# A change to a kernel

A Trainium2 kernel in raw Bass for eight cores. Each change is traced through the code before it is run; then its result is given, and at the end why.

## The inputs

From the reference program:

~~~python
kernel_name = 'mk_seq_postln_d2_jaxref_r8_5086c0'
~~~

The reference program's inputs, by name, type and shape, before any split over the cores:

~~~text
L0_attn_x: float32 [16, 256, 128]
L0_attn_log_A: float32 [128, 32]
L0_attn_B_w: float32 [32, 128]
L0_attn_B_b: float32 [32]
L0_attn_C_w: float32 [32, 128]
L0_attn_C_b: float32 [32]
L0_attn_D_skip: float32 [128]
L0_attn_dt_w: float32 [128, 128]
L0_attn_dt_b: float32 [128]
L0_ffn_w_freq_real: float32 [128, 128]
L0_ffn_w_freq_imag: float32 [128, 128]
L0_ffn_bias: float32 [128]
L1_attn_xk: float32 [4, 128, 128]
L1_attn_xv: float32 [4, 128, 128]
L1_attn_time_decay: float32 [128, 1]
L1_attn_time_first: float32 [128, 1]
L1_attn_time_mix_k: float32 [1, 1, 128]
L1_attn_time_mix_v: float32 [1, 1, 128]
L1_attn_time_mix_r: float32 [1, 1, 128]
L1_attn_Wk: float32 [128, 128]
L1_attn_Wv: float32 [128, 128]
L1_attn_Wr: float32 [128, 128]
L1_attn_Wo: float32 [128, 128]
L1_ffn_w_gate: float32 [352, 128]
L1_ffn_w_up: float32 [352, 128]
L1_ffn_w_down: float32 [128, 352]
~~~

## The kernel

This version passes the check below. Parts that the changes do not touch are left out, as marked.

~~~python
from contextlib import ExitStack
import numpy as np
import concourse.bass as bass
from concourse import mybir
F32 = mybir.dt.float32
BF16 = mybir.dt.bfloat16
ALU = mybir.AluOpType
ACT = mybir.ActivationFunctionType
AX = mybir.AxisListType
CORES = 8
P = 128
BATCH, SEQ = 16, 256
NSEQ = BATCH // CORES
T = NSEQ * SEQ
NT = T // P
TPS = SEQ // P
NST = 32
DL = P // NST
NG = P // DL
QD = P // 32
FF = 352
FCH = [(0, 128), (128, 128), (256, 96)]
NFT = len(FCH)
QB = 16
WGU = 2 * NFT * P
WQN = WGU + FF
LN_EPS = 1e-5
LN_SCALE = P ** -0.5
LN_SHIFT = (LN_EPS / P) ** 0.5
K_CLAMP, K_EPS = 60.0, 1e-8
X_STEPS = 7
SQ_SCALE = (2.0 ** 22 / 6.0) ** 0.5
SQ_BASE = 171.0 * 2.0 ** 15
TIE_DOWN = 1.0 + 2.0 ** -22
VEC_QUOTIENTS = (3,)
W_HALF, W_QUARTER = WQN // 2, WQN // 4
W_GRIDS = {7: 0, 8: 1, 13: 2, 15: 3}
W_SUMS = {14: 0, 16: 1, 17: 2, 18: 3}
W_DIFFS = {19: 0, 24: 1, 26: 2, 28: 3}
(V_DTB, V_BB, V_CB, V_D, V_DECAY, V_FIRST, V_MK, V_MV, V_MR, V_BIAS, V_LOGA) = range(11)
NV = V_LOGA + NG
F_DT = NV
F_ID4 = F_DT + P
F_S0 = F_ID4 + 32
F_BC = F_S0 + QD * DL
F_X = F_BC + 2 * NST
F_RED = F_X + T
F_ID = F_RED + 60
F_END = F_ID + P
F_SECOND = F_X + SEQ
(W_FR, W_FI, W_COS, W_SIN, W_NSIN, W_K, W_V, W_R, W_O, W_CEN, W_G) = range(11)
NW = W_CEN + 1
(C_LAM0, C_FIRST, C_LAM, C_EPS, C_D1, C_1MK, C_1MV, C_1MR) = range(8)
NGL = NG // QD
NF, NM = 2, 6
NB, NH = 4, 8
ITEMS = [((g, g + 1), s) for s in range(NSEQ) for g in range(0, NG, 2)]
NI = len(ITEMS)
N0 = NI // NSEQ
BATCHES = [[i, i + 1] for i in range(0, NI - 2, 2)] + [[NI - 2], [NI - 1]]
BATCH_OF = [b for b, items in enumerate(BATCHES) for _ in items]
B0 = BATCH_OF[N0 - 1] + 1
RED_LAG = 5
VEC_READS = (NI - 1,)
READ_COUNT = [sum(j not in VEC_READS for j in range(i + 1)) for i in range(NI)]
READ_COUNT_V = [sum(j in VEC_READS for j in range(i + 1)) for i in range(NI)]
DT_BANK, U_BANK = (0, 1), (2, 3, 4)
Y_BANK = (5, 6)
NU_BANK = len(U_BANK)
Z_BANK, B_BC, C_BC = 1, 7, 4
PREP_BANK = 7
UNITS = [(0, 0, TPS)] + [(1, t, 1) for t in range(TPS)]
NU = len(UNITS)
TILES_TO = [s * TPS + t0 + n for s, t0, n in UNITS]
UNIT_OF = [u for u, (_, _, n) in enumerate(UNITS) for _ in range(n)]
A_BANK, B_BANK = (7, 0, 2), (4, 1, 3)
V_BANK = (Y_BANK[0], Y_BANK[1], Y_BANK[0])
WG_BANK, WU_BANK, WD_BANK = B_BANK[1], B_BANK[2], A_BANK[0]
G_BANK, UP_BANK = (7, 4, 0, 2), (5, 6, 1, 3)
def build(nc, first_in, mats, wq_in, out):
    with ExitStack() as ctx:
        def sb(name, shape, dt=F32):
            return ctx.enter_context(nc.sbuf_tensor(name, shape, dt))
        def sem(name):
            return ctx.enter_context(nc.semaphore(name))
        def sems(name, n=NU):
            return [sem(f"{name}{i}") for i in range(n)]
        first = sb("first", [P, F_END])
        vec, w_dt, id4, w_bc = first[:, 0:NV], first[:, F_DT:F_DT + P], first[:, F_ID4:F_S0], first[:, F_BC:F_X]
        id_first = first[:, F_S0:F_BC]
        xt, red, ident = first[:, F_X:F_RED], first[:, F_RED:F_ID], first[:, F_ID:F_END]
# ... lines 92 to 132 left out
        def both(name, shape, dt=F32):
            return [sb(f"{name}{s}", shape, dt) for s in range(NSEQ)]
# ... lines 135 to 154 left out
        x3 = both("x3", [P, SEQ])
        xn = both("xn", [P, SEQ])
        xg = both("xg", [P, SEQ], BF16)
        xq = both("xq", [P, SEQ])
        xam = both("xam", [P, SEQ // QB])
        xsc = both("xsc", [P, SEQ // QB])
        xri = both("xri", [P, SEQ // QB])
        xqT = both("xqT", [P, SEQ])
        def tiles(name, shape, dt=F32):
            return [sb(f"{name}{t}", shape, dt) for t in range(NT)]
        hg = tiles("hg", [P, FF])
        hv = tiles("hv", [P, FF])
# ... lines 167 to 171 left out
        hqT = tiles("hqT", [P, len(FCH) * P])
# ... lines 173 to 175 left out
        bank = [ctx.enter_context(nc.psum_tensor(f"bank{i}", [P, T], F32)) for i in range(8)]
# ... lines 177 to 196 left out
        k_min = sem("key_clamped"); kc_ok = sem("key_exp"); kce_ok = sem("key_first")
        kv_ok = sem("key_value"); kve_ok = sem("key_value_first"); sk_ok = sem("key_scan")
        skv_ok = sem("key_value_scan"); wk_ok = sem("denominator"); wkv_ok = sem("numerator"); wkv0_ok = sem("numerator_vector"); o10_ok = sem("gated_numerator_vector")
        rec_ok = sem("denominator_inverse"); rec_half = sem("denominator_inverse_half"); th_ok = sem("gate_tanh"); o1_ok = sem("gated_numerator")
        oT_ok = sem("time_mix"); z3_mm = sem("time_mix_rows")
        sq3 = sem("norm3_squares"); rs3 = sem("norm3_rstd"); x3_ok = sem("x3_rows")
        xq_v = sems("x_quant_vector"); xg_ok = sems("x_grid"); hgrid_ok = sems("h_grid", NT); xq_tr = sem("x_quant_transposed"); xqT_ok = sem("x_quant_out")
        gu_mm = sems("gate_up", NT); hg_ok = sems("silu", NT); h_v = sems("h_quant_vector", NT)
        h_q = sems("h_quotient", NT); h_s = sems("h_scaled_back", NT); h_tr = sems("h_transposed", NT); hqT_ok = sems("h_transposed_out", NT)
        z4_mm = sems("ffn_rows", NT); sq4 = sems("norm4_squares", NT); rs4_ok = sems("norm4_rstd", NT)
        yo_ok = sems("out_rows", NT)
        def blocks(a):
            return a.rearrange("p (b e) -> p b e", e=QB)
        def spread(s):
            return s.unsqueeze(2).to_broadcast([P, s.shape[1], QB])
        def seqs(a):
            return a.rearrange("p (s t) -> p s t", s=NSEQ)
        def tile(a, i):
            return a[:, i * P:(i + 1) * P]
        def cols(u):
            _, t0, n = UNITS[u]
            return slice(t0 * P, (t0 + n) * P)
        def tiles_of(u):
            _, t0, n = UNITS[u]
            return range(t0, t0 + n)
        def seq_cols(s):
            return slice(s * SEQ, (s + 1) * SEQ)
        def slots(a, i):
            return a[:, seq_cols(ITEMS[i][1])].unsqueeze(1).to_broadcast([P, 2, SEQ])
        def x_quotient(u):
            c = cols(u)
            return bank[B_BANK[u]][:, 0:c.stop - c.start]
        def h_on_grid(t):
            return bank[UP_BANK[t]][:, 0:FF]
        def h_quotient(t):
            return h_on_grid(t) if t in VEC_QUOTIENTS else hn[t][:, :]
        block = ctx.enter_context(nc.Block())
        prepared = {}
        @block.sync
        def _(sp):
            sp.dma_start(first[:, 0:F_SECOND], first_in[:, 0:F_SECOND]).then_inc(s_first, 16)
            sp.dma_start(first[:, F_SECOND:], first_in[:, F_SECOND:]).then_inc(s_second, 16)
            sp.dma_start(wq[:, :], wq_in).then_inc(s_wq, 16)
            sp.dma_start(mat[:, W_FR:NW, :], mats[:, W_FR:NW, :]).then_inc(s_late, 16)
            for s in range(NSEQ):
                for j, (dt_done, u_done, n) in enumerate(((hi_dt, hi_u, 1), (hi_dt, hi_u, 2), (lo_dt, lo_u, 2))):
                    sp.wait_ge(dt_done, 2 * s + n)
                    sp.wait_ge(u_done, 2 * s + n)
                    for q in range(QD):
                        sp.dma_start(du3[32 * j:32 * j + 32, :, q, seq_cols(s)],
                                     part[32 * q:32 * q + 32, :, j, seq_cols(s)]).then_inc(moved, 16)
            for t in range(NT):
                sp.wait_ge(yo_ok[t], 1)
                sp.dma_start(out[t * P:(t + 1) * P, :], yo[t][:, :]).then_inc(s_out, 16)
            sp.wait_ge(s_out, 16 * NT)
        @block.gpsimd
        def _(pool):
            nc.gpsimd.memset(nhalf[:, :], -0.5).then_inc(g_prep, 1)
            nc.gpsimd.memset(shift[:, :], LN_SHIFT).then_inc(shift_ok, 1)
            nc.gpsimd.memset(base[:, :], SQ_BASE).then_inc(base_ok, 1)
            nc.gpsimd.memset(zeros[:, :], 0.0).then_inc(g_prep, 1)
            for s in range(NSEQ):
# ... lines 259 to 268 left out
            def lowest(s):
                c = seq_cols(s)
                for k, (hi, lo) in enumerate(((hi_dt, lo_dt), (hi_u, lo_u))):
                    pool.wait_ge(hi, 2 * s + 2)
                    pool.wait_ge(lo, 2 * s + 1)
                    nc.gpsimd.tensor_tensor(part[:, k, 2, c], rest[:, k, c], part[:, k, 1, c], ALU.subtract).then_inc(lo, 1)
            lowest(0)
            pool.wait_ge(c_ok, 1)
            def second_rest():
                c = seq_cols(1)
                for k, (whole, hi, lo) in enumerate(((dtt, hi_dt, lo_dt), (uu, hi_u, lo_u))):
                    pool.wait_ge(hi, 3)
                    nc.gpsimd.tensor_tensor(rest[:, k, c], whole[:, c], part[:, k, 0, c], ALU.subtract).then_inc(lo, 1)
            def second_dt_u():
                c = seq_cols(1)
                pool.wait_ge(sp_pos, 2)
                pool.wait_ge(sp_abs, 6)
                nc.gpsimd.tensor_tensor(dtt[:, c], pos[:, c], neg[:, c], ALU.add).then_inc(dt_ok, 1)
                pool.wait_ge(dt_ok, 2)
                pool.wait_ge(s_second, 16)
                nc.gpsimd.tensor_tensor(uu[:, c], dtt[:, c], xt[:, c], ALU.mult).then_inc(u_ok, 1)
            def read(i):
                if i == N0:
                    pool.wait_ge(c_ok, 2)
                pool.wait_ge(state_ok, i + 1)
                if i >= NH:
                    pool.wait_ge(red_ok, BATCH_OF[i - NH] + 1)
                nc.gpsimd.tensor_tensor(seqs(pp[i % NH][:, :]), seqs(hh[i % NH][:, :]), slots(crep, i),
                                        ALU.mult).then_inc(read_g, 1)
            def rsqrt(i, u, squares, done):
                s, t0, n = UNITS[u]
                w = slice(t0, t0 + n)
                pool.wait_ge(squares, TILES_TO[u])
                nc.gpsimd.tensor_tensor(rstd[s][:, i, w], ss[s][:, i, w], nhalf[:, w], ALU.pow).then_inc(done, 1)
            def numerator(u):
                s, c = UNITS[u][0], cols(u)
                pool.wait_ge(kve_ok, u + 1)
                pool.wait_ge(skv_ok, u + 1)
                nc.gpsimd.tensor_tensor(wkv[s][:, c], kve[s][:, c], skv[s][:, c], ALU.add).then_inc(wkv_ok, 1)
            def gated(u):
                s, c = UNITS[u][0], cols(u)
                pool.wait_ge(wkv_ok, u)
                pool.wait_ge(th_ok, 2 * u + 2)
                nc.gpsimd.tensor_tensor(o1[s][:, c], th[s][:, c], wkv[s][:, c], ALU.mult).then_inc(o1_ok, 1)
            def normalise_h(t):
                pool.wait_ge(h_v[t], 4)
                nc.gpsimd.tensor_tensor(blocks(hn[t][:, :]), blocks(hv[t][:, :]), spread(hri[t][:, :]),
                                        ALU.mult).then_inc(h_q[t], 1)
            def requantise_h(t):
                pool.wait_ge(h_v[t], 6)
                nc.gpsimd.tensor_tensor(blocks(hv[t][:, :]), blocks(hn[t][:, :]), spread(hsc[t][:, :]),
                                        ALU.mult).then_inc(h_s[t], 1)
            def weights_on_grid(q):
                c = slice(q * W_QUARTER, (q + 1) * W_QUARTER)
                pool.wait_ge(w_grid, 3 + q // 2)
                nc.gpsimd.tensor_tensor(wn[:, c], wn[:, c], wgrid[:, c], ALU.add).then_inc(w_pool, 1)
            def weights_rounded(q):
                c = slice(q * W_QUARTER, (q + 1) * W_QUARTER)
                pool.wait_ge(w_pool, 2 + q)
                nc.gpsimd.tensor_tensor(wn[:, c], wgrid[:, c], wn[:, c], ALU.subtract).then_inc(w_pool, 1)
            def back_on_scales(begin, end):
                c, b = slice(begin, end), slice(begin // QB, end // QB)
                pool.wait_ge(w_pool, 9)
                nc.gpsimd.tensor_tensor(blocks(wq[:, c]), blocks(wn[:, c]), spread(wsc[:, b]), ALU.mult).then_inc(w_pool, 1)
            def rsqrt4(t):
                pool.wait_ge(sq4[t], 1)
                nc.gpsimd.tensor_tensor(rs4[t][:, :], ss4[t][:, :], nhalf[:, 0:1], ALU.pow).then_inc(rs4_ok[t], 1)
# ... lines 336 to 377 left out
        def _(act):
            def step(ins, name):
                prepared[name] = len(prepared) + 1
                ins.then_inc(a_prep, 1)
# ... lines 382 to 384 left out
            def softplus(s):
                c = seq_cols(s)
                z = bank[PREP_BANK if s else Z_BANK][:, 0:SEQ]
                act.wait_ge(z_mm, s + 1)
                nc.scalar.activation(neg[:, c], z, ACT.Abs, bias=vec[:, V_DTB:V_DTB + 1]).then_inc(sp_abs, 1)
                act.wait_ge(sp_abs, 3 * s + 1)
                nc.scalar.activation(neg[:, c], neg[:, c], ACT.Exp, scale=-1.0).then_inc(sp_abs, 1)
                act.wait_ge(sp_abs, 3 * s + 2)
                nc.scalar.activation(neg[:, c], neg[:, c], ACT.Ln, bias=1.0).then_inc(sp_abs, 1)
# ... lines 394 to 396 left out
            def decay(i):
                act.wait_ge(dt_sp, i + 1)
                if i >= NB:
                    act.wait_ge(state_ok, i - NB + 1)
                a, dt = seqs(av[i % NB][:, :]), seqs(bank[DT_BANK[i % 2]][:, :])
                for k, g in enumerate(ITEMS[i][0]):
                    ins = nc.scalar.activation(a[:, k, 1:SEQ], dt[:, k, 1:SEQ], ACT.Exp, scale=asc[:, g:g + 1])
                ins.then_inc(decay_ok, 1)
            def split_high(s):
                c = seq_cols(s)
                act.wait_ge(dt_ok, s + 1)
                nc.scalar.activation(part[:, 0, 0, c], dtt[:, c], ACT.Copy).then_inc(hi_dt, 1)
                act.wait_ge(u_ok, s + 1)
                nc.scalar.activation(part[:, 1, 0, c], uu[:, c], ACT.Copy).then_inc(hi_u, 1)
            def split_middle(s):
                c = seq_cols(s)
                act.wait_ge(lo_dt, 2 * s + 1)
                nc.scalar.activation(part[:, 0, 1, c], rest[:, 0, c], ACT.Copy).then_inc(hi_dt, 1)
                act.wait_ge(lo_u, 2 * s + 1)
                nc.scalar.activation(part[:, 1, 1, c], rest[:, 1, c], ACT.Copy).then_inc(hi_u, 1)
            def first_c():
                act.wait_ge(c_mm, 1)
                nc.scalar.activation(crep[:, seq_cols(0)], bank[C_BC][:, 0:SEQ], ACT.Identity,
                                     bias=vec[:, V_CB:V_CB + 1]).then_inc(c_ok, 1)
            def second_b_c():
                c = seq_cols(1)
                act.wait_ge(c_mm, 2)
                nc.scalar.activation(brep[:, c], bank[PREP_BANK][:, 0:SEQ], ACT.Identity,
                                     bias=vec[:, V_BB:V_BB + 1]).then_inc(b_ok, 1)
                nc.scalar.activation(crep[:, c], bank[PREP_BANK][:, SEQ:T], ACT.Identity,
                                     bias=vec[:, V_CB:V_CB + 1]).then_inc(c_ok, 1)
# ... lines 428 to 471 left out
            def weights_grid(step_no):
                h = step_no % 2
                c = slice(h * W_HALF, (h + 1) * W_HALF)
                if step_no < 2:
                    act.wait_ge(w_pool, 1)
                    nc.scalar.activation(wgrid[:, c], wn[:, c], ACT.Square, scale=SQ_SCALE).then_inc(w_grid, 1)
                else:
                    act.wait_ge(w_grid, 1 + h)
                    act.wait_ge(base_ok, 1)
                    nc.scalar.activation(wgrid[:, c], wgrid[:, c], ACT.Identity, bias=base[:, :]).then_inc(w_grid, 1)
            def gate_weights():
                act.wait_ge(p_prep, 5)
                step(nc.scalar.activation(wgT[:, :], bank[WG_BANK][:, 0:FF], ACT.Copy, scale=TIE_DOWN ** -2), 'wgT')
            def up_weights():
                act.wait_ge(p_prep, 6)
                step(nc.scalar.activation(wuT[:, :], bank[WU_BANK][:, 0:FF], ACT.Copy, scale=TIE_DOWN ** -2), 'wuT')
            def down_weights():
                act.wait_ge(p_prep, 7)
                for j, (_, n) in enumerate(FCH):
                    step(nc.scalar.activation(wdT[0:n, j, :], bank[WD_BANK][0:n, j * P:(j + 1) * P], ACT.Copy,
                                              scale=TIE_DOWN ** -2), f'wdT {j}')
            def y_out(u):
                s, c = UNITS[u][0], cols(u)
                act.wait_ge(red_ok, (B0, len(BATCHES))[s])
                nc.scalar.activation(yT[s][:, c], bank[Y_BANK[s]][:, c], ACT.Copy).then_inc(y_sb, 1)
            def squares(i, u, src, done):
                s = UNITS[u][0]
                for k, t in enumerate(tiles_of(u)):
                    nc.scalar.activation(squared[:, i, s, t, :], src(k, t), ACT.Square, scale=LN_SCALE, bias=shift[:, :],
                                         accum_out=ss[s][:, i, t:t + 1]).then_inc(done, 1)
            def squares1(u):
                act.wait_ge(l1_mm, u + 1)
                squares(0, u, lambda k, t: bank[A_BANK[u]][:, 2 * k * P:(2 * k + 1) * P], sq1)
            def squares2(u):
                act.wait_ge(zc_ok, TILES_TO[u])
                squares(1, u, lambda k, t: zc[UNITS[u][0]][:, t, :], sq2)
            def x2_rows(u):
                s = UNITS[u][0]
                act.wait_ge(rs2, u + 1)
                for t in tiles_of(u):
                    nc.scalar.activation(x2[s][:, t, :], zc[s][:, t, :], ACT.Copy, scale=rstd[s][:, 1, t:t + 1]).then_inc(x2_ok, 1)
            def x2_out(u):
                s, c = UNITS[u][0], cols(u)
                act.wait_ge(x2_tr, u + 1)
                nc.scalar.activation(x2T[s][:, c.start + 1:c.stop + 1], bank[A_BANK[u]][:, 0:c.stop - c.start],
                                     ACT.Copy).then_inc(x2T_ok, 1)
            def key(u):
                s, c = UNITS[u][0], cols(u)
                act.wait_ge(k_min, u + 1)
                nc.scalar.activation(kc[s][:, c], kc[s][:, c], ACT.Exp).then_inc(kc_ok, 1)
            def key_first(u):
                s, c = UNITS[u][0], cols(u)
                act.wait_ge(kc_ok, u + 1)
                nc.scalar.activation(kce[s][:, c], kc[s][:, c], ACT.Identity, bias=cst[:, C_EPS:C_EPS + 1],
                                     scale=cst[:, C_FIRST:C_FIRST + 1]).then_inc(kce_ok, 1)
            def gate(u):
                s, c = UNITS[u][0], cols(u)
                act.wait_ge(r_mm, u + 1)
                nc.scalar.activation(th[s][:, c], bank[B_BANK[u]][:, 0:c.stop - c.start], ACT.Tanh, scale=0.5).then_inc(th_ok, 1)
                act.wait_ge(th_ok, 2 * u + 1)
                nc.scalar.activation(th[s][:, c], th[s][:, c], ACT.Identity, bias=1.0).then_inc(th_ok, 1)
            def key_value_first(u):
                s, c = UNITS[u][0], cols(u)
                act.wait_ge(kv_ok, u + 1)
                nc.scalar.activation(kve[s][:, c], kv[s][:, c], ACT.Copy, scale=cst[:, C_FIRST:C_FIRST + 1]).then_inc(kve_ok, 1)
            def squares3(u):
                act.wait_ge(z3_mm, u + 1)
                squares(2, u, lambda k, t: tile(bank[A_BANK[u]][:, :], k), sq3)
            def x3_rows(u):
                s = UNITS[u][0]
                act.wait_ge(rs3, u + 1)
                for k, t in enumerate(tiles_of(u)):
                    nc.scalar.activation(tile(x3[s][:, :], t), tile(bank[A_BANK[u]][:, :], k), ACT.Copy,
                                         scale=rstd[s][:, 2, t:t + 1]).then_inc(x3_ok, 1)
            def x_grid(u):
                s, c = UNITS[u][0], cols(u)
                act.wait_ge(xq_v[u], 4)
                nc.scalar.activation(xg[s][:, c], x_quotient(u), ACT.Square, scale=SQ_SCALE).then_inc(xg_ok[u], 1)
            def h_grid(t):
                act.wait_ge(h_q[t], 1)
                nc.scalar.activation(hgrid[t][:, :], h_quotient(t), ACT.Square, scale=SQ_SCALE).then_inc(hgrid_ok[t], 1)
            def xq_out(u):
                s, c = UNITS[u][0], cols(u)
                act.wait_ge(xq_tr, u + 1)
                nc.scalar.activation(xqT[s][:, c], bank[B_BANK[u]][:, SEQ:SEQ + c.stop - c.start], ACT.Copy).then_inc(xqT_ok, 1)
            def silu(t):
                act.wait_ge(gu_mm[t], 1)
                nc.scalar.activation(hg[t][:, :], bank[G_BANK[t]][:, 0:FF], ACT.Silu).then_inc(hg_ok[t], 1)
            def h_out(t):
                act.wait_ge(h_tr[t], 1)
                nc.scalar.activation(hqT[t][:, 0:2 * P], bank[UP_BANK[t]][:, 0:2 * P], ACT.Copy).then_inc(hqT_ok[t], 1)
                nc.scalar.activation(hqT[t][0:96, 2 * P:3 * P], bank[UP_BANK[t]][0:96, 2 * P:3 * P], ACT.Copy).then_inc(hqT_ok[t], 1)
            def squares4(t):
                s, i = divmod(t, TPS)
                act.wait_ge(z4_mm[t], 1)
                nc.scalar.activation(squared[:, 3, s, i, :], bank[G_BANK[t]][:, 0:P], ACT.Square, scale=LN_SCALE, bias=shift[:, :],
                                     accum_out=ss4[t][:, :]).then_inc(sq4[t], 1)
            def out_rows(t):
                act.wait_ge(rs4_ok[t], 1)
                nc.scalar.activation(yo[t][:, :], bank[G_BANK[t]][:, 0:P], ACT.Copy, scale=rs4[t][:, :]).then_inc(yo_ok[t], 1)
            act.wait_ge(shift_ok, 1)
            split_high(0)
# ... lines 574 to 619 left out
            key(2)
            key_first(2)
            key_value_first(2)
            gate(2)
            x3_rows(0)
            squares3(1)
            nc.scalar.preload_act_table_set("silu_and_others")
            x3_rows(1)
            squares3(2)
            x_grid(0)
            x3_rows(2)
            xq_out(0)
            x_grid(1)
            x_grid(2)
            silu(0)
            silu(1)
            xq_out(1)
            silu(2)
            h_grid(0)
            xq_out(2)
            h_grid(1)
            silu(3)
            h_out(0)
            h_grid(2)
            h_out(1)
            h_grid(3)
# ... lines 646 to 656 left out
        def _(dve):
# ... lines 658 to 662 left out
            def positive(s):
                c = seq_cols(s)
                dve.wait_ge(sp_abs, 3 * s + 1)
                nc.vector.tensor_scalar(pos[:, c], bank[PREP_BANK if s else Z_BANK][:, 0:SEQ], vec[:, V_DTB:V_DTB + 1], 0.0,
                                        ALU.add, ALU.max).then_inc(sp_pos, 1)
            def first_b():
                c = seq_cols(0)
                dve.wait_ge(b_mm, 1)
                nc.vector.tensor_scalar(brep[:, c], bank[B_BC][:, 0:SEQ], vec[:, V_BB:V_BB + 1], None,
                                        ALU.add).then_inc(b_ok, 1)
            def first_rest(k, whole, hi, lo):
                c = seq_cols(0)
                dve.wait_ge(hi, 1)
                nc.vector.tensor_tensor(rest[:, k, c], whole[:, c], part[:, k, 0, c], ALU.subtract).then_inc(lo, 1)
            def selectors_by_part():
                dve.wait_ge(s_second, 16)
                for j in range((NM - NF) // 2):
                    nc.vector.tensor_copy(selp[:, j, :, :, :], ident.rearrange("p (q d) -> p q d", q=QD)
                                          [:, :, DL * (j + 1):DL * (j + 2)].unsqueeze(3)
                                          .to_broadcast([P, QD, DL, NST])).then_inc(selp_v, 1)
            def first_dt_u():
                c = seq_cols(0)
                dve.wait_ge(sp_pos, 1)
                dve.wait_ge(sp_abs, 3)
                nc.vector.tensor_tensor(dtt[:, c], pos[:, c], neg[:, c], ALU.add).then_inc(dt_ok, 1)
                dve.wait_ge(dt_ok, 1)
                nc.vector.tensor_tensor(uu[:, c], dtt[:, c], xt[:, c], ALU.mult).then_inc(u_ok, 1)
            def weight_scales():
                dve.wait_ge(s_wq, 16)
                nc.vector.tensor_reduce(wam[:, :], blocks(wq[:, :]), AX.X, ALU.max,
                                        apply_absolute_value=True).then_inc(w_steps, 1)
                dve.wait_ge(w_steps, 1)
                nc.vector.tensor_scalar(wsc[:, :], wam[:, :], TIE_DOWN / 6.0, TIE_DOWN * 1e-12, ALU.mult, ALU.max).then_inc(w_steps, 1)
                dve.wait_ge(w_steps, 2)
                nc.vector.reciprocal(wri[:, :], wsc[:, :]).then_inc(w_steps, 1)
# ... lines 698 to 703 left out
            def drive(i):
                if i == 0:
                    dve.wait_ge(b_ok, 1)
                if i == N0:
                    dve.wait_ge(b_ok, 2)
                dve.wait_ge(u_sp, i + 1)
                driven = seqs(bank[U_BANK[i % NU_BANK]][:, :])
                nc.vector.tensor_tensor(driven, driven, slots(brep, i), ALU.mult).then_inc(drive_ok, 1)
            def scan(i):
                dve.wait_ge(drive_ok, i + 1)
                dve.wait_ge(decay_ok, i + 1)
                if i >= NH:
                    dve.wait_ge(read_g, READ_COUNT[i - NH])
                nc.vector.tensor_tensor_scan(hh[i % NH][:, :], av[i % NB][:, :], bank[U_BANK[i % NU_BANK]][:, :], 0.0,
                                             ALU.mult, ALU.add).then_inc(state_ok, 1)
            def read(i):
                dve.wait_ge(state_ok, i + 1)
                dve.wait_ge(c_ok, 1 if i < N0 else 2)
                if i >= NH:
                    dve.wait_ge(red_ok, BATCH_OF[i - NH] + 1)
                nc.vector.tensor_tensor(seqs(pp[i % NH][:, :]), seqs(hh[i % NH][:, :]), slots(crep, i),
                                        ALU.mult).then_inc(read_v, 1)
            def fourier_rows(u):
                s = UNITS[u][0]
                dve.wait_ge(rs1, u + 1)
                for k, t in enumerate(tiles_of(u)):
                    nc.vector.scalar_tensor_tensor(zc[s][:, t, :], bank[A_BANK[u]][:, (2 * k + 1) * P:(2 * k + 2) * P],
                                                   rstd[s][:, 0, t:t + 1], cb_rep[:, :], ALU.mult, ALU.add).then_inc(zc_ok, 1)
            def clamp(u):
                s, c = UNITS[u][0], cols(u)
                dve.wait_ge(k_mm, u + 1)
                nc.vector.tensor_scalar(kc[s][:, c], bank[A_BANK[u]][:, 0:c.stop - c.start], K_CLAMP, None,
                                        ALU.min).then_inc(k_min, 1)
            def decayed_sum(u, total, values, done):
                s, c = UNITS[u][0], cols(u)
                start = 0.0
                if c.start:
                    dve.wait_ge(done, u)
                    start = total[s][:, c.start:c.start + 1]
                nc.vector.tensor_tensor_scan(total[s][:, c.start + 1:c.stop + 1], lam_row[:, c], values[s][:, c], start,
                                             ALU.mult, ALU.add).then_inc(done, 1)
            def key_scan(u):
                dve.wait_ge(kc_ok, u + 1)
                decayed_sum(u, sk, kc, sk_ok)
            def key_value(u):
                s, c = UNITS[u][0], cols(u)
                dve.wait_ge(kc_ok, u + 1)
                dve.wait_ge(v_mm, u + 1)
                nc.vector.tensor_tensor(kv[s][:, c], kc[s][:, c], bank[V_BANK[u]][:, 0:c.stop - c.start],
                                        ALU.mult).then_inc(kv_ok, 1)
            def key_value_scan(u):
                dve.wait_ge(kv_ok, u + 1)
                decayed_sum(u, skv, kv, skv_ok)
            def denominator(u):
                s, c = UNITS[u][0], cols(u)
                dve.wait_ge(kce_ok, u + 1)
                dve.wait_ge(sk_ok, u + 1)
                nc.vector.tensor_tensor(wk[s][:, c], kce[s][:, c], sk[s][:, c], ALU.add).then_inc(wk_ok, 1)
            def first_half_inverse():
                dve.wait_ge(wk_ok, 1)
                nc.vector.reciprocal(rec[0][:, 0:P], wk[0][:, 0:P]).then_inc(rec_half, 1)
            def inverse(u):
                s, c = UNITS[u][0], cols(u) if u else slice(P, SEQ)
                dve.wait_ge(wk_ok, u + 1)
                nc.vector.reciprocal(rec[s][:, c], wk[s][:, c]).then_inc(rec_ok, 1)
            def first_numerator():
                dve.wait_ge(kve_ok, 1)
                dve.wait_ge(skv_ok, 1)
                nc.vector.tensor_tensor(wkv[0][:, :], kve[0][:, :], skv[0][:, 0:SEQ], ALU.add).then_inc(wkv0_ok, 1)
            def first_gated():
                dve.wait_ge(wkv0_ok, 1)
                dve.wait_ge(th_ok, 2)
                nc.vector.tensor_tensor(o1[0][:, :], th[0][:, :], wkv[0][:, :], ALU.mult).then_inc(o10_ok, 1)
            def time_mix(u):
                s, c = UNITS[u][0], cols(u)
                dve.wait_ge(rec_ok, u + 1)
                if u == 0:
                    dve.wait_ge(rec_half, 1)
                    dve.wait_ge(o10_ok, 1)
                else:
                    dve.wait_ge(o1_ok, u)
                nc.vector.tensor_tensor(oT[s][:, c], o1[s][:, c], rec[s][:, c], ALU.mult).then_inc(oT_ok, 1)
            def quantise_x(u, begin, end):
                s, c = UNITS[u][0], cols(u)
                b = slice(c.start // QB, c.stop // QB)
                for step in range(begin, end):
                    if step == 0:
                        dve.wait_ge(x3_ok, TILES_TO[u])
                    else:
                        dve.wait_ge(xq_v[u], step)
                    if step == 0:
                        ins = nc.vector.tensor_reduce(xam[s][:, b], blocks(x3[s][:, c]), AX.X, ALU.max,
                                                      apply_absolute_value=True)
                    if step == 1:
                        ins = nc.vector.tensor_scalar(xsc[s][:, b], xam[s][:, b], TIE_DOWN / 6.0, TIE_DOWN * 1e-12, ALU.mult, ALU.max)
                    if step == 2:
                        ins = nc.vector.reciprocal(xri[s][:, b], xsc[s][:, b])
                    if step == 3:
                        ins = nc.vector.tensor_tensor(blocks(x_quotient(u)), blocks(x3[s][:, c]), spread(xri[s][:, b]), ALU.mult)
                    if step == 4:
                        dve.wait_ge(xg_ok[u], 1)
                        ins = nc.vector.scalar_tensor_tensor(x_quotient(u), xg[s][:, c], SQ_BASE, x_quotient(u), ALU.add, ALU.add)
                    if step == 5:
                        ins = nc.vector.scalar_tensor_tensor(xn[s][:, c], xg[s][:, c], SQ_BASE, x_quotient(u), ALU.add, ALU.subtract)
                    if step == 6:
                        ins = nc.vector.tensor_tensor(blocks(xq[s][:, c]), blocks(xn[s][:, c]), spread(xsc[s][:, b]), ALU.mult)
                    ins.then_inc(xq_v[u], 1)
            def hidden(t, begin, end):
                for step in range(begin, end):
                    if step == 0:
                        dve.wait_ge(hg_ok[t], 1)
                        ins = nc.vector.tensor_tensor(hv[t][:, :], hg[t][:, :], bank[UP_BANK[t]][:, 0:FF], ALU.mult)
                    else:
                        dve.wait_ge(h_v[t], step)
                    if step == 1:
                        ins = nc.vector.tensor_reduce(ham[t][:, :], blocks(hv[t][:, :]), AX.X, ALU.max,
                                                      apply_absolute_value=True)
                    if step == 2:
                        ins = nc.vector.tensor_scalar(hsc[t][:, :], ham[t][:, :], TIE_DOWN / 6.0, TIE_DOWN * 1e-12, ALU.mult, ALU.max)
                    if step == 3:
                        ins = nc.vector.reciprocal(hri[t][:, :], hsc[t][:, :])
                    ins.then_inc(h_v[t], 1)
            def quotient_h(t):
                dve.wait_ge(h_v[t], 4)
                nc.vector.tensor_tensor(blocks(h_quotient(t)), blocks(hv[t][:, :]), spread(hri[t][:, :]),
                                        ALU.mult).then_inc(h_q[t], 1)
            def round_h(t):
                dve.wait_ge(hgrid_ok[t], 1)
                nc.vector.scalar_tensor_tensor(h_on_grid(t), hgrid[t][:, :], SQ_BASE, h_quotient(t), ALU.add,
                                               ALU.add).then_inc(h_v[t], 1)
                dve.wait_ge(h_v[t], 5)
                nc.vector.scalar_tensor_tensor(hn[t][:, :], hgrid[t][:, :], SQ_BASE, h_on_grid(t), ALU.add,
                                               ALU.subtract).then_inc(h_v[t], 1)
            def rescale_h(t):
                dve.wait_ge(h_v[t], 6)
                nc.vector.tensor_tensor(blocks(hv[t][:, :]), blocks(hn[t][:, :]), spread(hsc[t][:, :]),
                                        ALU.mult).then_inc(h_s[t], 1)
            dve.wait_ge(g_prep, 2 + 3 * NSEQ + NB)
            drive(0)
            scan(0)
            weight_scales()
            drive(1)
            for i in range(1, NI):
                if i + 1 < NI:
# ... lines 848 to 881 left out
            time_mix(1)
            inverse(2)
            time_mix(2)
            quantise_x(0, 0, 4)
            quantise_x(0, 4, X_STEPS)
            quantise_x(1, 0, 4)
            quantise_x(2, 0, 2)
            quantise_x(1, 4, 5)
            quantise_x(2, 2, 3)
            quantise_x(1, 5, 6)
            quantise_x(2, 3, 4)
            quantise_x(1, 6, X_STEPS)
            quantise_x(2, 4, X_STEPS)
            hidden(0, 0, 4)
            hidden(1, 0, 4)
            round_h(0)
            hidden(2, 0, 4)
            round_h(1)
            hidden(3, 0, 4)
            quotient_h(3)
            round_h(2)
            round_h(3)
            rescale_h(3)
        @block.tensor
        def _(pe):
            def mm(o, lhsT, rhs, start=True, stop=True, **kw):
                return nc.tensor.matmul(o, lhsT, rhs, start=start, stop=stop, **kw)
            pe.wait_ge(idle_ok, 1)
            for _ in range(14):
                mm(bank[Y_BANK[0]][:, 0:SEQ], idle[:, 0:P], idle[:, 0:SEQ])
# ... lines 912 to 959 left out
            def skip(s):
                pe.wait_ge(a_prep, prepared['diag'])
                pe.wait_ge(s_second, 16)
                mm(bank[Y_BANK[s]][:, 0:SEQ], diag[:, :], xt[:, s * SEQ:(s + 1) * SEQ], True, False,
                   skip_group_check=True)
# ... lines 965 to 978 left out
            def second_dt():
                pe.wait_ge(s_second, 16)
                pe.wait_ge(b_ok, 1)
                mm(bank[PREP_BANK][:, 0:SEQ], w_dt, xt[:, seq_cols(1)]).then_inc(z_mm, 1)
            def second_b_c():
                pe.wait_ge(sp_abs, 4)
                pe.wait_ge(sp_pos, 2)
                mm(bank[PREP_BANK][:, 0:SEQ], w_b, xt[:, seq_cols(1)]).then_inc(b_mm, 1)
                mm(bank[PREP_BANK][:, SEQ:T], w_c, xt[:, seq_cols(1)]).then_inc(c_mm, 1)
            def weights(o, parts, by=ident):
                for at, n, src, m in parts:
                    ins = mm(o[0:n, at:at + m], src, by[0:m, 0:m])
                ins.then_inc(p_prep, 1)
# ... lines 992 to 1017 left out
            def gate_up_transposes():
                pe.wait_ge(w_pool, 10)
                weights(bank[WG_BANK], [(f, P, wq[0:n, j * P:(j + 1) * P], n) for j, (f, n) in enumerate(FCH)])
                weights(bank[WU_BANK], [(f, P, wq[0:n, (NFT + j) * P:(NFT + j + 1) * P], n) for j, (f, n) in enumerate(FCH)])
            def down_transposes():
                pe.wait_ge(w_pool, 11)
                pe.wait_ge(k_min, 1)
                weights(bank[WD_BANK], [(j * P, n, wq[:, WGU + f:WGU + f + n], P) for j, (f, n) in enumerate(FCH)],
                        mat[:, W_CEN, :])
            def centred(u):
                s = UNITS[u][0]
                pe.wait_ge(y_sb, u + 1)
                if u == 0:
                    pe.wait_ge(a_prep, prepared['woc'])
                for k, t in enumerate(tiles_of(u)):
                    ins = mm(bank[A_BANK[u]][:, 2 * k * P:(2 * k + 2) * P], tile(yT[s][:, :], t),
                             mat[:, W_CEN:W_G + 1, :].rearrange("p a d -> p (a d)"))
                ins.then_inc(l1_mm, 1)
            def x2_transpose(u):
                s = UNITS[u][0]
                pe.wait_ge(x2_ok, TILES_TO[u])
                for k, t in enumerate(tiles_of(u)):
                    ins = nc.tensor.transpose(tile(bank[A_BANK[u]][:, :], k), x2[s][:, t, :], ident)
                ins.then_inc(x2_tr, 1)
            def product(i, o, u, done):
                s, c = UNITS[u][0], cols(u)
                mm(o, wmix[:, 2 * i, :], x2T[s][:, c.start + 1:c.stop + 1], True, False)
                mm(o, wmix[:, 2 * i + 1, :], x2T[s][:, c], False, True).then_inc(done, 1)
            def value_product(u):
                c = cols(u)
                pe.wait_ge(x2T_ok, u + 1)
                if u == 1:
                    pe.wait_ge(y_sb, NU)
                if u == 2:
                    pe.wait_ge(kv_ok, 1)
                product(1, bank[V_BANK[u]][:, 0:c.stop - c.start], u, v_mm)
            def key_product(u):
                c = cols(u)
                pe.wait_ge(x2T_ok, u + 1)
                product(0, bank[A_BANK[u]][:, 0:c.stop - c.start], u, k_mm)
            def gate_product(u):
                c = cols(u)
                if u == 0:
                    pe.wait_ge(state_ok, NI - 2)
                else:
                    pe.wait_ge(a_prep, prepared['wgT' if u == 1 else 'wuT'])
                product(2, bank[B_BANK[u]][:, 0:c.stop - c.start], u, r_mm)
            def keep_warm(n, b):
                for _ in range(n):
                    mm(bank[b][:, :], idle[:, 0:P], idle[:, :])
            def time_mix_rows(u):
                s = UNITS[u][0]
                pe.wait_ge(kv_ok, u + 1)
                if u == 0:
                    pe.wait_ge(a_prep, len(prepared))
                for k, t in enumerate(tiles_of(u)):
                    o = tile(bank[A_BANK[u]][:, :], k)
                    mm(o, x2T[s][:, 1 + t * P:1 + (t + 1) * P], mat[:, W_CEN, :], True, False)
                    if k == 0:
                        pe.wait_ge(oT_ok, u + 1)
                    ins = mm(o, tile(oT[s][:, :], t), woc[:, :], False, True)
                ins.then_inc(z3_mm, 1)
            def xq_transpose(u):
                s = UNITS[u][0]
                pe.wait_ge(xq_v[u], X_STEPS)
                for k, t in enumerate(tiles_of(u)):
                    ins = nc.tensor.transpose(bank[B_BANK[u]][:, SEQ + k * P:SEQ + (k + 1) * P], tile(xq[s][:, :], t), ident)
                ins.then_inc(xq_tr, 1)
            def gate_up(t):
                s, i = divmod(t, TPS)
                pe.wait_ge(xqT_ok, UNIT_OF[t] + 1)
                mm(bank[G_BANK[t]][:, 0:FF], tile(xqT[s][:, :], i), wgT[:, :])
                mm(bank[UP_BANK[t]][:, 0:FF], tile(xqT[s][:, :], i), wuT[:, :]).then_inc(gu_mm[t], 1)
            def h_transpose(t):
                pe.wait_ge(h_s[t], 1)
                for j, (f, n) in enumerate(FCH):
                    ins = nc.tensor.transpose(bank[UP_BANK[t]][0:n, j * P:(j + 1) * P], hv[t][:, f:f + n], ident)
                ins.then_inc(h_tr[t], 1)
            def down(t):
                s, i = divmod(t, TPS)
                o = bank[G_BANK[t]][:, 0:P]
                pe.wait_ge(hg_ok[t], 1)
                mm(o, ident, tile(x3[s][:, :], i), True, False)
                pe.wait_ge(hqT_ok[t], 2)
                for j, (f, n) in enumerate(FCH):
                    ins = mm(o, hqT[t][0:n, j * P:(j + 1) * P], wdT[0:n, j, :], False, j == len(FCH) - 1)
                ins.then_inc(z4_mm[t], 1)
            summed = 0
            for i in range(NI):
# ... lines 1107 to 1145 left out
            xq_transpose(0)
            keep_warm(2, V_BANK[1])
            gate_up(0)
            gate_up(1)
            xq_transpose(1)
            gate_up(2)
            xq_transpose(2)
            gate_up(3)
            pe.wait_ge(h_v[0], 1)
            keep_warm(6, G_BANK[0])
            h_transpose(0)
            pe.wait_ge(h_v[1], 1)
            keep_warm(5, G_BANK[1])
            h_transpose(1)
            down(0)
            down(1)
            keep_warm(5, UP_BANK[0])
            h_transpose(2)
            keep_warm(2, UP_BANK[0])
            h_transpose(3)
            down(2)
            down(3)
def constants():
    i = np.arange(P)
    ang = 2.0 * np.pi * ((i[:, None] * i[None, :]) % P) / P
    cos, sin = np.cos(ang), np.sin(ang)
    centre = np.eye(P) - 1.0 / P
    red = np.zeros((DL, NST, 60), np.float32)
    for dl in range(DL):
        red[dl, :, 28 + dl] = 1.0
    id4 = np.tile(np.eye(32, dtype=np.float32), (QD, 1))
    id4[3 * 32:] = 0.0
    f = lambda a: a.astype(np.float32)
    return f(np.eye(P)), f(centre), f(cos), f(sin), f(-sin), id4, red.reshape(P, 60)
def layout(v):
    ident, centre, cos, sin, nsin, id4, red = constants()
    a = lambda n: np.asarray(v[n])
    col = lambda n: a(n).reshape(-1, 1)
    rep = lambda n: np.tile(a(n).reshape(-1, 1), (DL, 1))
# ... lines 1185 to 1200 left out
def kernel(**inputs):
# ... lines 1202 to 1208 left out
    ins = {n: nc.dram_tensor(n, v.shape, mybir.dt.from_np(v.dtype), kind="ExternalInput").ap() for n, v in maps[0].items()}
    out = nc.dram_tensor("out_rows", (T, P), F32, kind="ExternalOutput").ap()
# ... lines 1211 to 1214 left out
~~~

## The check

Each version is built for the chip and then run in the instruction-level simulator with its race detector on. The run must end, and the outputs must be finite and agree with the reference within bounds. A version can fail by a data race, a semaphore race, a deadlock, NaN or inf, wrong values, a read of memory that it has not written, or a refusal by the build. The simulator fills memory that was never written with NaN and refuses most reads of bytes that still belong to an earlier tile.

## Change 1, to the kernel above

~~~diff
--- before.py
+++ after.py
@@ -77,6 +77,7 @@
 V_BANK = (Y_BANK[0], Y_BANK[1], Y_BANK[0])
 WG_BANK, WU_BANK, WD_BANK = B_BANK[1], B_BANK[2], A_BANK[0]
 G_BANK, UP_BANK = (7, 4, 0, 2), (5, 6, 1, 3)
+LAST_CHUNK_BANK = UP_BANK[0]
 def build(nc, first_in, mats, wq_in, out):
     with ExitStack() as ctx:
         def sb(name, shape, dt=F32):
@@ -200,7 +201,7 @@
         rec_ok = sem("denominator_inverse"); rec_half = sem("denominator_inverse_half"); th_ok = sem("gate_tanh"); o1_ok = sem("gated_numerator")
         oT_ok = sem("time_mix"); z3_mm = sem("time_mix_rows")
         sq3 = sem("norm3_squares"); rs3 = sem("norm3_rstd"); x3_ok = sem("x3_rows")
-        xq_v = sems("x_quant_vector"); xg_ok = sems("x_grid"); hgrid_ok = sems("h_grid", NT); xq_tr = sem("x_quant_transposed"); xqT_ok = sem("x_quant_out")
+        xq_v = sems("x_quant_vector", NSEQ); xg_ok = sems("x_grid", NSEQ); hgrid_ok = sems("h_grid", NT); xq_tr = sem("x_quant_transposed"); xqT_ok = sem("x_quant_out")
         gu_mm = sems("gate_up", NT); hg_ok = sems("silu", NT); h_v = sems("h_quant_vector", NT)
         h_q = sems("h_quotient", NT); h_s = sems("h_scaled_back", NT); h_tr = sems("h_transposed", NT); hqT_ok = sems("h_transposed_out", NT)
         z4_mm = sems("ffn_rows", NT); sq4 = sems("norm4_squares", NT); rs4_ok = sems("norm4_rstd", NT)
@@ -223,9 +224,8 @@
             return slice(s * SEQ, (s + 1) * SEQ)
         def slots(a, i):
             return a[:, seq_cols(ITEMS[i][1])].unsqueeze(1).to_broadcast([P, 2, SEQ])
-        def x_quotient(u):
-            c = cols(u)
-            return bank[B_BANK[u]][:, 0:c.stop - c.start]
+        def x_quotient(s):
+            return bank[B_BANK[s]][:, 0:SEQ]
         def h_on_grid(t):
             return bank[UP_BANK[t]][:, 0:FF]
         def h_quotient(t):
@@ -543,24 +543,23 @@
                 for k, t in enumerate(tiles_of(u)):
                     nc.scalar.activation(tile(x3[s][:, :], t), tile(bank[A_BANK[u]][:, :], k), ACT.Copy,
                                          scale=rstd[s][:, 2, t:t + 1]).then_inc(x3_ok, 1)
-            def x_grid(u):
-                s, c = UNITS[u][0], cols(u)
-                act.wait_ge(xq_v[u], 4)
-                nc.scalar.activation(xg[s][:, c], x_quotient(u), ACT.Square, scale=SQ_SCALE).then_inc(xg_ok[u], 1)
+            def x_grid(s):
+                act.wait_ge(xq_v[s], 4)
+                nc.scalar.activation(xg[s][:, :], x_quotient(s), ACT.Square, scale=SQ_SCALE).then_inc(xg_ok[s], 1)
             def h_grid(t):
                 act.wait_ge(h_q[t], 1)
                 nc.scalar.activation(hgrid[t][:, :], h_quotient(t), ACT.Square, scale=SQ_SCALE).then_inc(hgrid_ok[t], 1)
-            def xq_out(u):
-                s, c = UNITS[u][0], cols(u)
-                act.wait_ge(xq_tr, u + 1)
-                nc.scalar.activation(xqT[s][:, c], bank[B_BANK[u]][:, SEQ:SEQ + c.stop - c.start], ACT.Copy).then_inc(xqT_ok, 1)
+            def xq_out(s):
+                act.wait_ge(xq_tr, s + 1)
+                nc.scalar.activation(xqT[s][:, :], bank[B_BANK[s]][:, SEQ:T], ACT.Copy).then_inc(xqT_ok, 1)
             def silu(t):
                 act.wait_ge(gu_mm[t], 1)
                 nc.scalar.activation(hg[t][:, :], bank[G_BANK[t]][:, 0:FF], ACT.Silu).then_inc(hg_ok[t], 1)
             def h_out(t):
                 act.wait_ge(h_tr[t], 1)
                 nc.scalar.activation(hqT[t][:, 0:2 * P], bank[UP_BANK[t]][:, 0:2 * P], ACT.Copy).then_inc(hqT_ok[t], 1)
-                nc.scalar.activation(hqT[t][0:96, 2 * P:3 * P], bank[UP_BANK[t]][0:96, 2 * P:3 * P], ACT.Copy).then_inc(hqT_ok[t], 1)
+                if t < NT - 1:
+                    nc.scalar.activation(hqT[t][0:96, 2 * P:3 * P], bank[UP_BANK[t]][0:96, 2 * P:3 * P], ACT.Copy).then_inc(hqT_ok[t], 1)
             def squares4(t):
                 s, i = divmod(t, TPS)
                 act.wait_ge(z4_mm[t], 1)
@@ -623,20 +622,18 @@
             gate(2)
             x3_rows(0)
             squares3(1)
-            nc.scalar.preload_act_table_set("silu_and_others")
             x3_rows(1)
             squares3(2)
             x_grid(0)
             x3_rows(2)
+            nc.scalar.preload_act_table_set("silu_and_others")
             xq_out(0)
             x_grid(1)
-            x_grid(2)
             silu(0)
             silu(1)
             xq_out(1)
+            h_grid(0)
             silu(2)
-            h_grid(0)
-            xq_out(2)
             h_grid(1)
             silu(3)
             h_out(0)
@@ -783,14 +780,13 @@
                 else:
                     dve.wait_ge(o1_ok, u)
                 nc.vector.tensor_tensor(oT[s][:, c], o1[s][:, c], rec[s][:, c], ALU.mult).then_inc(oT_ok, 1)
-            def quantise_x(u, begin, end):
-                s, c = UNITS[u][0], cols(u)
-                b = slice(c.start // QB, c.stop // QB)
+            def quantise_x(s, begin, end):
+                c, b = slice(0, SEQ), slice(0, SEQ // QB)
                 for step in range(begin, end):
                     if step == 0:
-                        dve.wait_ge(x3_ok, TILES_TO[u])
+                        dve.wait_ge(x3_ok, (s + 1) * TPS)
                     else:
-                        dve.wait_ge(xq_v[u], step)
+                        dve.wait_ge(xq_v[s], step)
                     if step == 0:
                         ins = nc.vector.tensor_reduce(xam[s][:, b], blocks(x3[s][:, c]), AX.X, ALU.max,
                                                       apply_absolute_value=True)
@@ -799,15 +795,15 @@
                     if step == 2:
                         ins = nc.vector.reciprocal(xri[s][:, b], xsc[s][:, b])
                     if step == 3:
-                        ins = nc.vector.tensor_tensor(blocks(x_quotient(u)), blocks(x3[s][:, c]), spread(xri[s][:, b]), ALU.mult)
+                        ins = nc.vector.tensor_tensor(blocks(x_quotient(s)), blocks(x3[s][:, c]), spread(xri[s][:, b]), ALU.mult)
                     if step == 4:
-                        dve.wait_ge(xg_ok[u], 1)
-                        ins = nc.vector.scalar_tensor_tensor(x_quotient(u), xg[s][:, c], SQ_BASE, x_quotient(u), ALU.add, ALU.add)
+                        dve.wait_ge(xg_ok[s], 1)
+                        ins = nc.vector.scalar_tensor_tensor(x_quotient(s), xg[s][:, c], SQ_BASE, x_quotient(s), ALU.add, ALU.add)
                     if step == 5:
-                        ins = nc.vector.scalar_tensor_tensor(xn[s][:, c], xg[s][:, c], SQ_BASE, x_quotient(u), ALU.add, ALU.subtract)
+                        ins = nc.vector.scalar_tensor_tensor(xn[s][:, c], xg[s][:, c], SQ_BASE, x_quotient(s), ALU.add, ALU.subtract)
                     if step == 6:
                         ins = nc.vector.tensor_tensor(blocks(xq[s][:, c]), blocks(xn[s][:, c]), spread(xsc[s][:, b]), ALU.mult)
-                    ins.then_inc(xq_v[u], 1)
+                    ins.then_inc(xq_v[s], 1)
             def hidden(t, begin, end):
                 for step in range(begin, end):
                     if step == 0:
@@ -838,6 +834,9 @@
                 dve.wait_ge(h_v[t], 6)
                 nc.vector.tensor_tensor(blocks(hv[t][:, :]), blocks(hn[t][:, :]), spread(hsc[t][:, :]),
                                         ALU.mult).then_inc(h_s[t], 1)
+            def last_h_out(t):
+                dve.wait_ge(h_tr[t], 1)
+                nc.vector.tensor_copy(hqT[t][0:96, 2 * P:3 * P], bank[LAST_CHUNK_BANK][0:96, 2 * P:3 * P]).then_inc(hqT_ok[t], 1)
             dve.wait_ge(g_prep, 2 + 3 * NSEQ + NB)
             drive(0)
             scan(0)
@@ -885,13 +884,7 @@
             quantise_x(0, 0, 4)
             quantise_x(0, 4, X_STEPS)
             quantise_x(1, 0, 4)
-            quantise_x(2, 0, 2)
-            quantise_x(1, 4, 5)
-            quantise_x(2, 2, 3)
-            quantise_x(1, 5, 6)
-            quantise_x(2, 3, 4)
-            quantise_x(1, 6, X_STEPS)
-            quantise_x(2, 4, X_STEPS)
+            quantise_x(1, 4, X_STEPS)
             hidden(0, 0, 4)
             hidden(1, 0, 4)
             round_h(0)
@@ -902,6 +895,7 @@
             round_h(2)
             round_h(3)
             rescale_h(3)
+            last_h_out(3)
         @block.tensor
         def _(pe):
             def mm(o, lhsT, rhs, start=True, stop=True, **kw):
@@ -1077,27 +1071,28 @@
                         pe.wait_ge(oT_ok, u + 1)
                     ins = mm(o, tile(oT[s][:, :], t), woc[:, :], False, True)
                 ins.then_inc(z3_mm, 1)
-            def xq_transpose(u):
-                s = UNITS[u][0]
-                pe.wait_ge(xq_v[u], X_STEPS)
-                for k, t in enumerate(tiles_of(u)):
-                    ins = nc.tensor.transpose(bank[B_BANK[u]][:, SEQ + k * P:SEQ + (k + 1) * P], tile(xq[s][:, :], t), ident)
+            def xq_transpose(s):
+                pe.wait_ge(xq_v[s], X_STEPS)
+                for k, t in enumerate(range(TPS)):
+                    ins = nc.tensor.transpose(bank[B_BANK[s]][:, SEQ + k * P:SEQ + (k + 1) * P], tile(xq[s][:, :], t), ident)
                 ins.then_inc(xq_tr, 1)
             def gate_up(t):
                 s, i = divmod(t, TPS)
-                pe.wait_ge(xqT_ok, UNIT_OF[t] + 1)
+                pe.wait_ge(xqT_ok, s + 1)
                 mm(bank[G_BANK[t]][:, 0:FF], tile(xqT[s][:, :], i), wgT[:, :])
                 mm(bank[UP_BANK[t]][:, 0:FF], tile(xqT[s][:, :], i), wuT[:, :]).then_inc(gu_mm[t], 1)
             def h_transpose(t):
                 pe.wait_ge(h_s[t], 1)
                 for j, (f, n) in enumerate(FCH):
-                    ins = nc.tensor.transpose(bank[UP_BANK[t]][0:n, j * P:(j + 1) * P], hv[t][:, f:f + n], ident)
+                    b = LAST_CHUNK_BANK if t == NT - 1 and j == NFT - 1 else UP_BANK[t]
+                    ins = nc.tensor.transpose(bank[b][0:n, j * P:(j + 1) * P], hv[t][:, f:f + n], ident)
                 ins.then_inc(h_tr[t], 1)
+            def down_residual(t):
+                s, i = divmod(t, TPS)
+                pe.wait_ge(hg_ok[t], 1)
+                mm(bank[G_BANK[t]][:, 0:P], ident, tile(x3[s][:, :], i), True, False)
             def down(t):
-                s, i = divmod(t, TPS)
                 o = bank[G_BANK[t]][:, 0:P]
-                pe.wait_ge(hg_ok[t], 1)
-                mm(o, ident, tile(x3[s][:, :], i), True, False)
                 pe.wait_ge(hqT_ok[t], 2)
                 for j, (f, n) in enumerate(FCH):
                     ins = mm(o, hqT[t][0:n, j * P:(j + 1) * P], wdT[0:n, j, :], False, j == len(FCH) - 1)
@@ -1149,7 +1144,6 @@
             gate_up(1)
             xq_transpose(1)
             gate_up(2)
-            xq_transpose(2)
             gate_up(3)
             pe.wait_ge(h_v[0], 1)
             keep_warm(6, G_BANK[0])
@@ -1157,11 +1151,14 @@
             pe.wait_ge(h_v[1], 1)
             keep_warm(5, G_BANK[1])
             h_transpose(1)
+            down_residual(0)
             down(0)
+            down_residual(1)
             down(1)
-            keep_warm(5, UP_BANK[0])
+            keep_warm(4, UP_BANK[0])
             h_transpose(2)
-            keep_warm(2, UP_BANK[0])
+            down_residual(2)
+            down_residual(3)
             h_transpose(3)
             down(2)
             down(3)
~~~

### Trace

1. The hunks in diff order.
- New constant `LAST_CHUNK_BANK = UP_BANK[0]`, which is bank 5.
- `xq_v` and `xg_ok` shrink from 3 semaphores to `NSEQ` = 2.
- `x_quotient(s)` is `bank[B_BANK[s]][:, 0:SEQ]`: bank 4 for s=0, bank 1 for s=1.
- `x_grid`, `xq_out` go per sequence. `h_out` omits its second copy for t=3.
- ACT order: the table preload moves after `x3_rows(2)`; `x_grid(2)` and `xq_out(2)` go; `h_grid(0)` precedes `silu(2)`.
- `quantise_x` goes per sequence, and the DVE interleaving goes.
- New DVE `last_h_out(3)`, bank 5 to `hqT[3]`, increments `hqT_ok[3]`.
- PE: `xq_transpose(s)`; `gate_up` waits `s + 1`; `h_transpose(3)` puts chunk 2 into bank 5; `down` is split into `down_residual` and `down`; `keep_warm` 5 becomes 4, and the final `keep_warm(2, …)` goes.

2. Constants. UNITS = [(0,0,2),(1,0,1),(1,1,1)], B_BANK = (4,1,3), A_BANK = (7,0,2), G_BANK = (7,4,0,2), UP_BANK = (5,6,1,3). The printed uses of `xq_v` and `xg_ok` index only 0 and 1 now. Lines 336 to 377 and 646 to 656 are left out; nothing is assumed of them beyond the printed helpers.

3. Is x3 complete before quantising? Step 0 waits `x3_ok` at `(s + 1) * TPS`: 2 and 4. `x3_rows(0)` gives 2 increments, `x3_rows(1)` one and `x3_rows(2)` one, all on ACT, total 4. For s=1 the wait therefore covers both tiles of `x3[1]`. It closes there.

4. Shapes at s=1. `b = slice(0, SEQ // QB)` is 16 blocks, matching `xam[s]` of `[P, 16]`. Step 3 writes bank 1 columns 0:256 in full. `x_grid(1)` waits `xq_v[1]` at 4 and reads the same 256 columns into `xg[1]`; step 4 waits `xg_ok[1]`. Steps 5 and 6 wait on 5 and 6, and the count ends at 7 = X_STEPS. The PE transposes write columns 256:384 and 384:512, and `xq_out` reads `SEQ:T` = 256:512 into a 256-wide `xqT[s]`. Everything fits.

5. Does anything else still use bank 1, where the quotient is now twice as wide? `gate_product(1)` wrote columns 0:128 and `gate(1)` read them before o1, oT and `x3_rows(1)`. `gate_product(1)` itself waits `prepared['wgT']`, so the weight copy is finished too. `xq_transpose(1)` waits `xq_v[1]` at 7, after both the ACT read (through `xg_ok`) and the last DVE access to the bank. No two engines meet in that bank.

6. `gate_up`. Waits are `xqT_ok` 1, 1, 2, 2, and `xq_out` gives one increment per sequence. t=1 writes bank 4 once `xq_out(0)` has read it. t=2 writes bank 1 once `xq_out(1)` has read it, and bank 0, whose reader `x3_rows(1)` lies behind `x3_ok` 4. t=3 writes bank 2, likewise behind `x3_rows(2)`, and bank 3, last used by `gate(2)`, which precedes `gated(2)`, `time_mix(2)` and hence `x3_rows(2)`. The removed `xq_out(2)` wait had protected bank 3 only against the x quotient of unit 2, which no longer exists.

7. Can the ACT order deadlock? `x_grid(0)` needs DVE steps 0 to 3 of s=0, which need `x3_rows(0)`, earlier on ACT. `xq_out(0)` needs steps 4 to 6 and PE. `x_grid(1)` needs `x3_ok` 4, met by `x3_rows(2)` two calls earlier. `xq_out(1)` needs steps 4 to 6 after `xg_ok[1]`. Then `h_grid(0)` waits `h_q[0]`, produced by `normalise_h(0)` after `hidden(0, 0, 4)`, which needs only `silu(0)`. On DVE `hidden(1, …)` comes next and needs `silu(1)`, already issued; `round_h(0)` then needs `h_grid(0)`. `hidden(2)` needs `silu(2)`, directly after. `h_grid(1)` precedes `silu(3)`, as `round_h(1)` precedes `hidden(3)`. Pool's call order is left out, but `normalise_h(0)` itself depends on nothing later than `silu(0)`. No printed cycle appears.

8. Does the preload move leave a function outside its table set? Before it now run Copy and Square in `x3_rows(1)`, `squares3(2)`, `x_grid(0)`, `x3_rows(2)`. Squares and Copy already ran before it, in `squares3(1)` and `x3_rows(0)`. The Trainium skill's ScalarE page says cheap functions such as copy appear in every set as filler, and that the back end puts a load before any activation that needs one. Silu still comes after the preload.

9. `h_transpose(3)` into bank 5: is an earlier reader still there? Bank 5 was read by `hidden(0)` on DVE, and `h_transpose(0)` waited `h_s[0]` behind that. `h_out(0)` then read it on ACT, and `down(0)` waits `hqT_ok[0]` at 2; since t=0 < 3, both copies are counted. `keep_warm(4, UP_BANK[0])` comes after `down(0)` on PE. The Trainium skill's TensorE page states that matmuls start and complete in program order, so those warm-up writes land before the transpose. After it PE writes only banks 0 and 2.

10. `last_h_out(3)` waits `h_tr[3]` at 1, carried by the j=2 transpose, the last of three. It reads rows 0:96, columns 256:384 of bank 5, exactly what was written. Meanwhile ACT's `h_out(3)` reads bank 3, so the two concurrent readers are in different banks, as the skill's PSUM page demands. A DVE copy with fp32 PSUM input and SBUF output is legal. Its wait is reachable: `rescale_h(3)`, just before it on DVE, gives `h_s[3]`.

11. `hqT_ok[3]` has two engines incrementing it. Can `down(3)` pass early? ACT adds 1 and DVE adds 1; the total is 2 and the wait is 2, so both are necessary in either order. `hqT[3]` is disjoint: 0:256 by ACT, 256:384 by DVE.

12. `down_residual(2)` and `(3)` run before `h_transpose(3)`. They write banks 0 and 2 with start True, after `hg_ok[2]` and `hg_ok[3]`, so silu has finished reading. Between them and `down(2)` PE writes only banks 3 and 5, and the zero region is a single bank, so the open sums survive. `down(2)` and `down(3)` add with start False and stop on j=2. x3 is finished before silu. Neither residual wait is behind h_tr[3]: `silu(3)` precedes `h_out(0)` on ACT. `down` no longer defines `s, i`, and does not use them.

13. Removal of the last `keep_warm(2, …)` takes no wait or increment with it, and bank 5 is still initialised for the read by the transpose itself.

14. Weighing: counts, shapes, banks and queue orders all agree in the printed code. The riskiest new access is the DVE read of bank 5 in `last_h_out(3)`; `dve.wait_ge(h_tr[t], 1)` closes its read, and the `hqT_ok[0]` wait in `down(0)` closes the reuse of the bank. The remaining doubt lies in the unprinted Pool and final ACT order. The forecast is a pass.

Verdict before the run: it passes the check (chance of passing: 92 in 100).

### Result

The version passed the check. It also gave the right result on a Trainium2 chip.

## Why change 1 passed

A near version failed with a data race:

~~~text
PsumBankConflict: PSUM bank conflict (core 0): Activation READ(bank3) and the earlier DVE READ(bank3) both use PSUM bank 3, partitions 0-31, and nothing orders them: the earlier instruction is DVE instruction #149 and engine Activation is only synchronized with DVE instructions through #148.
Prior Instruction I-1018 : DVE TensorCopy wait:S[h_transposed3]>=1 out=[dt.float32@hqT3_set+256:[[384, 96], [1, 128]]] in=[dt.float32@bank3_set+256:[[512, 96], [1, 128]]]  update:S[h_transposed_out3]++1
[cut]
~~~

From that version to this one:

~~~diff
--- before.py
+++ after.py
@@ -78,4 +78,5 @@
 WG_BANK, WU_BANK, WD_BANK = B_BANK[1], B_BANK[2], A_BANK[0]
 G_BANK, UP_BANK = (7, 4, 0, 2), (5, 6, 1, 3)
+LAST_CHUNK_BANK = UP_BANK[0]
 def build(nc, first_in, mats, wq_in, out):
     with ExitStack() as ctx:
@@ -836,5 +837,5 @@
             def last_h_out(t):
                 dve.wait_ge(h_tr[t], 1)
-                nc.vector.tensor_copy(hqT[t][0:96, 2 * P:3 * P], bank[UP_BANK[t]][0:96, 2 * P:3 * P]).then_inc(hqT_ok[t], 1)
+                nc.vector.tensor_copy(hqT[t][0:96, 2 * P:3 * P], bank[LAST_CHUNK_BANK][0:96, 2 * P:3 * P]).then_inc(hqT_ok[t], 1)
             dve.wait_ge(g_prep, 2 + 3 * NSEQ + NB)
             drive(0)
@@ -1084,5 +1085,6 @@
                 pe.wait_ge(h_s[t], 1)
                 for j, (f, n) in enumerate(FCH):
-                    ins = nc.tensor.transpose(bank[UP_BANK[t]][0:n, j * P:(j + 1) * P], hv[t][:, f:f + n], ident)
+                    b = LAST_CHUNK_BANK if t == NT - 1 and j == NFT - 1 else UP_BANK[t]
+                    ins = nc.tensor.transpose(bank[b][0:n, j * P:(j + 1) * P], hv[t][:, f:f + n], ident)
                 ins.then_inc(h_tr[t], 1)
             def down_residual(t):
~~~

The place most easily broken is the last evacuation of the transposed hidden tile, which the change splits between two engines. ACT's `h_out(3)` copies columns 0:256 of `bank[UP_BANK[3]]`, bank 3. DVE's `last_h_out(3)` copies columns 256:384. Both wait only for `h_tr[3]` at 1, so nothing orders the two reads.

What keeps it right is `b = LAST_CHUNK_BANK if t == NT - 1 and j == NFT - 1 else UP_BANK[t]`, paired with `bank[LAST_CHUNK_BANK]` in the DVE copy: chunk 2 goes to bank 5.

The near version kept chunk 2 in bank 3, and its message names that conflict: the DVE TensorCopy I-1018, waiting `h_transposed3`, against an Activation read of bank3. That read is likely the first copy of `h_out(3)`. The rule comes from the message and from the PSUM page: two engines in one bank and quadrant collide, reads against reads and disjoint columns included.

In the kernel before the change ACT made both copies itself, in queue order, so DVE never read bank 3 alongside it.

Bank 5 is free. `h_out(0)` is its last ACT reader, and `down(0)` waits `hqT_ok[0]` at 2 before PE reaches `keep_warm(4, UP_BANK[0])` and `h_transpose(3)`. `down(3)` needs both increments of `hqT_ok[3]`.

The trace in hindsight. The forecast was right. Step 10 decided it: it saw that the two concurrent readers use banks 3 and 5. Step 9 closed the reuse of bank 5, and step 11 the shared semaphore.

Step 7 has one false count: "met by `x3_rows(2)` two calls earlier". With the preload and `xq_out(0)` in between, it is three calls before `x_grid(1)`; the order argument stands.

Step 7 left the Pool call order open, and the last step added the final ACT order. The pass settles for this build that neither stops the run, and the chip gave the right result.

To carry over. When one engine's PSUM evacuation is split between ACT and DVE behind the same wait, check that the two reads fall in different banks (or quadrants), because disjoint columns of one bank still collide. Then check that the borrowed bank's last reader is waited for before PE rewrites it.
